# A change to a kernel

A Trainium2 kernel in raw Bass. Each change is traced through the code before it is run; then its result is given, and at the end why.

## The inputs

From the reference program:

~~~python
kernel_name = 'mk_seq_postln_d1_jaxref_r4_80aa3b'
~~~

The reference program's inputs, by name, type and shape:

~~~text
L0_attn_x: float32 [8, 512, 256]
L0_attn_ln1_w: float32 [256]
L0_attn_ln1_b: float32 [256]
L0_attn_Wqk: float32 [64, 256]
L0_attn_bqk: float32 [64]
L0_attn_Wv: float32 [512, 256]
L0_attn_bv: float32 [512]
L0_attn_Wg: float32 [512, 256]
L0_attn_bg: float32 [512]
L0_attn_Wo: float32 [256, 512]
L0_attn_bo: float32 [256]
L0_attn_ln2_w: float32 [256]
L0_attn_ln2_b: float32 [256]
L0_attn_gamma: float32 [4, 64]
L0_attn_beta: float32 [4, 64]
L0_attn_pos_emb: float32 [65]
L0_ffn_Wfc_s: float32 [256, 1024]
L0_ffn_bfc_s: float32 [1024]
L0_ffn_Wproj_s: float32 [1024, 256]
L0_ffn_bproj_s: float32 [256]
L0_ffn_Wr: float32 [256, 8]
L0_ffn_Wfc: float32 [8, 256, 1024]
L0_ffn_bfc: float32 [8, 1024]
L0_ffn_Wproj: float32 [8, 1024, 256]
L0_ffn_bproj: float32 [8, 256]
~~~

## The kernel

This version passes the check below. Parts that the changes do not touch are left out, as marked.

~~~python
from contextlib import ExitStack
import numpy as np
import concourse.bass as bass
from concourse import mybir
F32 = mybir.dt.float32
F32R = mybir.dt.float32r
BF16 = mybir.dt.bfloat16
I32 = mybir.dt.int32
U32 = mybir.dt.uint32
ALU = mybir.AluOpType
ACT = mybir.ActivationFunctionType
AX = mybir.AxisListType.X
P = 128
B, T, D = 8, 512, 256
N = B * T
QK = 64
E = 512
G = 64
MAX_REL = 32
HID = 1024
NE = 8
KD = D // P
KE = E // P
KH = HID // P
TT = T // P
NT = N // P
S = 512
ST = S // P
HS = S // 2
HT = HS // P
SHARED = N // S
FIRST = SHARED - 2
UNITS = (2 * N - NE) // HS + NE
BIG = (UNITS - NE) // 2
SMALL = UNITS - 2 * BIG
assert SMALL >= NE
ROUTED = BIG + SMALL
# ... lines 38 to 44 stand in the diff
RSQRT_SEED = float(0x5F3759DF)
BQK, GQ, GK, BQ, BK, L1W, L1B, BG = 0, 2, 4, 6, 8, 10, 12, 14
NVEC = 18
def is_int(n):
    return isinstance(n, int)
def size(r, small):
    return HT if (r >= BIG if is_int(r) else small) else ST
def tiles(r, small):
    if r >= BIG if is_int(r) else small:
        return BIG * (ST - HT) + r * HT
    return r * ST
def need(engine, sem, n):
    if not is_int(n) or n > 0:
        engine.wait_ge(sem, n)
class Links:
    def __init__(self, engine, sem):
        self.engine, self.sem, self.base, self.k, self.loop = engine, sem, 0, 0, None
# ... lines 62 to 65 left out
    def total(self):
        return self.base + self.k
    def at(self, base):
# ... lines 69 to 94 left out
def build(nc, a, out):
    ctx = ExitStack()
    def sem(name):
        return ctx.enter_context(nc.semaphore(name))
# ... lines 99 to 105 stand in the diff
        ones2 = keep("ones2", [P, P], F32R)
        logits = keep("logits", [P, NT, NE], F32)
        wstage = keep("wstage", [P, 2, KD * HID], F32)
        SHW = 1 - FIRST % 2
# ... lines 110 to 118 left out
        bank = [ctx.enter_context(nc.psum_tensor(f"bank{i}", [P, 512], F32)) for i in range(8)]
        attention(nc, a, locals())
        experts(nc, a, out, locals())
def attention(nc, a, shared):
    ident, ones2, logits = (shared[k] for k in ("ident", "ones2", "logits"))
    wstage, wfc1, wpj1, bpj_raw, bpj = (shared[k] for k in ("wstage", "wfc1", "wpj1", "bpj_raw", "bpj"))
# ... lines 125 to 131 stand in the diff
        pair = lambda n, s: [sb(n + p, s, F32R) for p in "hl"]
        vec = sb("vec", [P, NVEC])
# ... lines 134 to 144 left out
        empty = sb("empty", [P, ROW])
# ... lines 146 to 161 left out
        x1 = sb("x1", [P, TT, D])
        x1T = sb("x1T", [P, KD, T])
        x1h, x1l = pair("x1", [P, KD, T])
        st = sb("st", [P, 2 * TT, 6])
        mean = sb("mean", [P, 2 * TT])
        var, rs, tmp = sb("var", [P, 2 * TT]), sb("rs", [P, 2 * TT]), sb("tmp", [P, 2 * TT])
# ... lines 168 to 180 left out
        filled = sem("slots_emptied")
# ... lines 182 to 192 left out
        x1h_rd, x1l_rd, sh_st, x1_st = (sem(n) for n in ("x1h_ready", "x1l_ready", "parts_stored", "x1_stored"))
        tab_rd, zeroed = sem("tables_ready"), sem("bias_tiles_zeroed")
# ... lines 195 to 200 stand in the diff
        CONSTS = 7
        def stages(b):
            is_main, ahead = (not is_int(b) or b < B), (not is_int(b) or b < B - 1)
            return is_main, ahead, not is_int(b) or 1 <= b <= B, not is_int(b) or 2 <= b <= B + 1
        def steps(engine, step, last_in_loop=B - 1, end=B + 2):
# ... lines 206 to 211 left out
        def bidx(ap, b):
            return ap[bass.ds(b, 1)].rearrange("b p t d -> (b p) t d")
        weights, raws = (wv, wqk, wg, wo), (raw_v, raw_qk, raw_g, raw_o)
        @block.sync
        def _(sp):
            sp.dma_start(x_in[:, :, :], bidx(x_view, 0)).then_inc(ld_x, 16)
            def load(done, *pairs):
                for dst, src in pairs:
                    sp.dma_start(dst, src).then_inc(done, 16)
# ... lines 221 to 227 left out
            sp.dma_start(x_in[:, :, :], bidx(x_view, 1)).then_inc(ld_x, 16)
# ... lines 229 to 234 left out
            def first_parts(n):
                done, dst = (((g_mm, 4 * B), (xTh[:, :, :], xTl[:, :, :])), ((o_mm, 2 * B), (uh[:, 0:KD, :], uh[:, KD:, :])))[n]
                sp.wait_ge(*done)
                sp.wait_ge(sh_st, 32 * (B - 2))
                for q in range(2):
                    sp.dma_start(dst[q].bitcast(F32), XHL[n].rearrange("p (q k n) -> q p k n", q=2, k=KD)[q]).then_inc(ld_xT[n], 16)
            def step(b):
                main, ahead, o, last = stages(b)
                if is_int(b) and b >= B:
                    first_parts(b - B)
                if o:
                    need(sp, res_used, b - 1)
                    sp.dma_start(x_res[:, :, :], bidx(x_view, b - 1)).then_inc(ld_r, 16)
                c = b - 2
# ... lines 249 to 254 stand in the diff
                        sp.dma_start(x_in[:, :, :], bidx(x_view, b + 2)).then_inc(ld_x, 16)
                if main:
                    sp.wait_ge(lql_rd, b + 1)
                    sp.dma_start(lq[0:QK, :].bitcast(F32), qkr[QK:P, 1, :]).then_inc(lq_rd, 16)
                if last:
                    dst = XHL[bass.ds(c, 1)].rearrange("b p n -> (b p) n")
                    sp.wait_ge(x1h_rd, 2 * c + 2)
                    sp.dma_start(dst[:, 0:KD * T], x1h[:, :, :].bitcast(F32).rearrange("p k n -> p (k n)")).then_inc(sh_st, 16)
                    sp.wait_ge(x1l_rd, 2 * c + 2)
# ... lines 264 to 279 stand in the diff
                nc.gpsimd.memset(tile[:, :].bitcast(F32), 0.0).then_inc(zeroed, 1)
            nc.gpsimd.memset(lgT[:, :], 0.0)
            nc.gpsimd.memset(att[:, :, :], 0.0).then_inc(tab_rd, 1)
            pool.wait_ge(ld_s, 16)
            for c in range(2):
                w = (wfc1, wpj1)[c]
                src = wstage[:, c, :].rearrange("p (k n) -> p k n", k=w[0].shape[1])
                nc.gpsimd.tensor_scalar(w[0][:, :, :], src, 1.0, 0.0, ALU.mult, ALU.add).then_inc(split_s, 1)
                pool.wait_ge(split_s, 2 * c + 1)
                nc.gpsimd.tensor_tensor(w[1][:, :, :], src, w[0][:, :, :].bitcast(F32), ALU.subtract).then_inc(split_s, 1)
            pool.wait_ge(split_s, 4)
        @block.scalar
        def _(act):
# ... lines 293 to 304 left out
            def normed(o, i, k, done):
                for t in range(TT):
                    last = nc.scalar.activation(o[:, t, :], i[:, t, :], ACT.Identity, scale=rs[:, k + t:k + t + 1],
                                                bias=shift[:, k + t:k + t + 1])
                last.then_inc(done, 1)
# ... lines 310 to 319 left out
            def step(b):
                main, ahead, o, last = stages(b)
                at = lambda n: is_int(b) and b == n
                def keys():
# ... lines 324 to 326 left out
                    copy(kT[:, :, :].rearrange("p t (o n) -> p t o n", o=2),
                         bank[4][:, :].rearrange("p (t o n) -> p t o n", t=TT, o=2)[:, :, 1:2, :].to_broadcast([P, TT, 2, QK])).then_inc(kT_ev, 1)
# ... lines 329 to 332 left out
                if at(B + 2):
                    beside(7)
                if not is_int(b) or b >= 3:
                    act.wait_ge(lg_mm, b - 2)
# ... lines 337 to 343 stand in the diff
                        act.wait_ge(q_mm, 2 * b + s + 1)
                        need(act, qkr_rd, 2 * (b - 1) + s + 1)
# ... lines 346 to 401 left out
        def _(dve):
            link = Links(dve, dve_own)
            tt = nc.vector.tensor_tensor
            stt = nc.vector.scalar_tensor_tensor
            def norm(o, i, k):
                return nc.vector.tensor_scalar(o, i, mean[:, k:k + 1], rs[:, k:k + 1], ALU.subtract, ALU.mult)
            def rstd(lo, hi):
                moments(nc, link, st[:, lo:hi, :], mean[:, lo:hi], var[:, lo:hi], tmp[:, lo:hi])
                rsqrt(nc, link, rs[:, lo:hi], half[:, lo:hi], var[:, lo:hi], tmp[:, lo:hi])
            def stats(tiles, k, wait=None):
                for t, ap in enumerate(tiles):
                    if wait:
                        wait(t)
                    last = nc.vector.bn_stats(st[:, k + t, :], ap)
                link(last)
            def shifts(lo, hi):
                stt(shift[:, lo:hi], mean[:, lo:hi], -1.0, rs[:, lo:hi], ALU.mult, ALU.mult).then_inc(scale_rd, 1)
            def xT_rest(b):
                for c in range(KD):
                    dve.wait_ge(xTh_rd, 2 * b + c + 1)
                    tt(xTl[:, c, :], xT[:, c, :], xTh[:, c, :].bitcast(F32), ALU.subtract).then_inc(xTl_rd, 1)
            def bias_rows(dst, src):
                link(nc.vector.tensor_copy(dst, src))
                tt(dst[LO:BR], src[LO:BR], dst[LO:BR].bitcast(F32), ALU.subtract).then_inc(tab_rd, 1)
            def beside(*chunks):
                for j in chunks:
                    dve.wait_ge(hh_rd, j + 1)
                    tt(e_hl[j % 4], e_h[j % 2], e_hh[j % 4].bitcast(F32), ALU.subtract).then_inc(hl_rd, 1)
            def step(b):
                main, ahead, o, last = stages(b)
                at = lambda n: is_int(b) and b == n
# ... lines 433 to 449 left out
                if main:
# ... lines 451 to 458 left out
                    stt(heads[:, 1, :], qkr[:, 1, :], vec[:, GK + 1:GK + 2], heads[:, 1, :], ALU.mult, ALU.add).then_inc(heads_rd, 1)
                    stt(heads[:, 0, :], qkr[:, 1, :], vec[:, GQ + 1:GQ + 2], heads[:, 0, :], ALU.mult, ALU.add).then_inc(heads_rd, 1)
                if o:
                    yo = [bank[6 + t // 2][:, t % 2 * D:t % 2 * D + D] for t in range(TT)]
                    dve.wait_ge(ld_r, 16 * b)
                    tt(x_res[:, :, :], x_res[:, :, :], ln2[:, 1:2, :].to_broadcast([P, TT, D]), ALU.add).then_inc(res_rd, 1)
# ... lines 465 to 553 left out
        def _(pe):
# ... lines 555 to 559 left out
            def transposes(src, banks, done):
                for c in range(KD):
                    for t in range(TT):
                        last = tr(bank[banks[c]][:, t * P:(t + 1) * P], src[:, t, c * P:(c + 1) * P], ident[:, :])
                    last.then_inc(done, 1)
            def fc(j):
# ... lines 566 to 570 left out
                rows = slice(j * P, (j + 1) * P)
# ... lines 572 to 591 left out
            def step(b):
                main, ahead, o, last = stages(b)
                c = b - 2
                at = lambda n: is_int(b) and b == n
# ... lines 596 to 653 left out
                def gate():
                    if at(0):
                        pe.wait_ge(wl_rd, 3)
                    for m in range(KE):
                        pe.wait_ge(v_ev, 4 * b + m + 1)
                        rows = slice(m * P, (m + 1) * P)
# ... lines 660 to 685 left out
                if main:
                    pe.wait_ge(kvl_rd, b + 1)
                    pe.wait_ge(lq_rd, 16 * b + 16)
                    for m in range(KE):
# ... lines 690 to 693 left out
                        rows = slice(m * P, (m + 1) * P)
# ... lines 695 to 720 left out
                if at(B + 2):
                    for j in (5, 6, 7):
                        proj(j)
            pe.wait_ge(ld_v0, 32)
            pe.wait_ge(xn_ready, 1)
            transposes(xn, (7, 0), xT_mm)
            pe.wait_ge(tab_rd, 2)
            steps(pe, step, end=B + 3)
STEP_LINKS, BLOCK_LINKS, SMALL_LINKS = 33, 9, 1
def experts(nc, a, out, shared):
    ident, ones2, logits = (shared[k] for k in ("ident", "ones2", "logits"))
# ... lines 732 to 738 stand in the diff
        SHW = shared["SHW"]
        wfc = [[sb(f"wfc0{p}", [P, KD, HID], F32R) for p in "hl"]]
# ... lines 741 to 743 left out
        rows = sb("rows", [P, NT, ROW])
        acc = sb("acc", [P, NT, D])
        xh, xl = [xTh, uh[:, 0:KD, :]], [xTl, uh[:, KD:, :]]
        xb = sb("xb", [P, ST, ROW])
        RING = 4
        h = [sb(f"h{i}", [P, S]) for i in range(2)]
        hh = [sb(f"hh{i}", [P, S], F32R) for i in range(RING)]
        hl = [sb(f"hl{i}", [P, S], F32R) for i in range(RING)]
# ... lines 752 to 760 stand in the diff
        cnt = sb("cnt", [P, 8, NT])
        small_t = sb("small", [P, max(NE * MOST, BIG * NE)])
        n_big, n_small, start_big, start_small = (sb(n, [P, NE]) for n in ("n_big", "n_small", "start_big", "start_small"))
        pos = [sb(f"pos{i}", [P, NT], I32) for i in range(2)]
        owner_f = sb("owner_f", [P, ROUTED])
        owner = sb("owner", [P, ROUTED], I32)
        cst = sb("cst", [P, a["route"].shape[1]])
        tri = sb("tri", [P, 2, P])
        trib = sb("trib", [P, 2, P], BF16)
        st = sb("mst", [P, 2 * TT, 6])
        m_now, r_now, var, tmp = (sb(n, [P, 2 * TT]) for n in ("m_now", "r_now", "mvar", "mtmp"))
        half = sb("mhalf", [P, 2 * TT], I32)
        mean, rs = sb("mmean", [P, NT]), sb("mrs", [P, NT])
# ... lines 774 to 782 stand in the diff
        y_ev, y_out = sem("y_evacuated"), sem("results_scattered")
        cum_rd, tri_rd, st_rd = sem("counts_read"), sem("masks_ready"), sem("statistics_ready")
        meta_rd = sem("slots_meta_ready")
        acc_rd = sem("acc_ready")
        e_rd, both_rd, cum_mm, own_rd = sem("exp_ready"), sem("choices_ready"), sem("counts_product"), sem("owners_ready")
        d_rd, rows_rd = sem("logits_shifted"), sem("rows_ready")
        sent = [[sem(f"rows_sent{i}{k}") for k in range(2)] for i in range(2)]
# ... lines 790 to 801 stand in the diff
        LATE = range(FIRST + ROUTED, SHARED + ROUTED)
        WITH_T = PLAIN[0:4] + [("T", 0)] + PLAIN[4:6] + [("T", 1)] + PLAIN[6:8]
        def side(r):
            return (r + FIRST) % 2
        def uses(r, i):
            return (r - side(i)) * 16
        def buffer(n, i, r):
            return i if r is not None else side(ROUTED) if late(n) else SHW
        def late(n):
# ... lines 811 to 823 stand in the diff
            blocks_fn(FIRST - 1, (FIRST - 1) % 2, FIRST_T, 0, r_next=0)
            blocks_fn(FIRST, side(0), WITH_T, 2, r=0, r_next=1)
            blocks_fn(FIRST + 1, side(1), WITH_T, 0, r=1, r_next=2)
# ... lines 827 to 836 left out
        def _(sp):
            def parts(n, i):
                src = XHL[bass.ds(n, 1)].rearrange("b p (q n) -> (b p) q n", q=2)
                for q, dst in enumerate((xh, xl)):
                    sp.dma_start(dst[i][:, :, :].bitcast(F32).rearrange("p k n -> p (k n)"), src[:, q, :]).then_inc(ld_xT[i], 16)
            sp.dma_start(cst[:, :], a["route"]).then_inc(ld_c, 16)
# ... lines 843 to 849 stand in the diff
            sp.wait_ge(own_rd, 1)
            def expert(r, i, small=False):
                e = sp.value_load(owner[0:1, bass.ds(r, 1)], min_val=0, max_val=NE - 1)
                w = a["wall"][bass.ds(e, 1)].rearrange("e p a n -> (e p) a n")
                for c in range(2):
                    need(sp, w_rd[c], r * 4)
                    sp.dma_start(wstage[:, c, :], w[:, c, :]).then_inc(ld_w[c], 16)
                    if c == 0:
                        if is_int(r) and r == 0:
                            for k in range(2):
                                for part in range(2):
                                    sp.wait_ge(sent[k][part], 16 * NT // 2)
                        need(sp, t_mm, r * 2)
                        need(sp, meta_rd, r)
                        nt = size(r, small)
                        src = xs_view[0][bass.ds(r, 1)] if nt == ST else xs_view[1][bass.ds(r - BIG, 1)]
                        sp.dma_start(xb[:, 0:nt, :], src.rearrange("r p t w -> (r p) t w")).then_inc(ld_xb, 16)
                sp.wait_ge(h_ev, (r + FIRST - 1) * KH)
                sp.dma_start(bfc[i][:, :], a["bfc"][bass.ds(e, 1)].rearrange("e p n -> (e p) n")).then_inc(ld_b[i], 16)
                sp.dma_start(bpj_raw[i][:, :], a["bproj"][bass.ds(e, 1)].rearrange("e p n -> (e p) n")).then_inc(ld_b[i], 16)
# ... lines 870 to 877 left out
            for c in range(2):
                sp.wait_ge(w_rd[c], ROUTED * 4)
                sp.dma_start(wstage[:, c, :], a["wall"][NE][:, c, :]).then_inc(ld_w[c], 16)
            sp.wait_ge(h_ev, LATE[0] * KH - KH)
            w = side(ROUTED)
            sp.dma_start(bfc[w][:, :], a["bfc"][NE]).then_inc(ld_b[w], 16)
            sp.dma_start(bpj_raw[w][:, :], a["bproj"][NE]).then_inc(ld_b[w], 16)
            for n in LATE:
                sp.wait_ge(fc_mm, (n - 1) * KH)
# ... lines 887 to 898 stand in the diff
        @block.gpsimd
        def _(pool):
            pool.wait_ge(pos_rd, 1)
            pool.wait_ge(ld_rows0, 16)
            pool.wait_ge(ld_rows, 16)
            for m, (k, part) in enumerate(((0, range(NT)), (1, range(NT // 2)), (1, range(NT // 2, NT)))):
# ... lines 905 to 921 stand in the diff
                w = (wfc, wpj)[c][side(r)][0][:].rearrange("p k n -> p (k n)")
                n = KD * HID // 4
                for q in range(4):
                    cols = slice(q * n, (q + 1) * n)
                    nc.gpsimd.tensor_scalar(w[:, cols], wstage[:, c, cols], 1.0, 0.0, ALU.mult, ALU.add).then_inc(whi_rd[c], 1)
            for r in range(ROUTED):
                if pool_splits(r + 2, False):
                    weights_hi(r + 2, 0)
# ... lines 930 to 944 stand in the diff
                act.wait_ge(pj_mm, (r + FIRST + 1) * KH)
                act.wait_ge(meta_rd, r + 1)
                need(act, y_out, tiles(r, small) * 16)
                for t in range(size(r, small)):
                    nc.scalar.activation(y[:, t, :], yb[i][t // 2][:, t % 2 * D:t % 2 * D + D], ACT.Copy,
                                         scale=gate[i][:, t:t + 1]).then_inc(y_ev, 1)
            def tokens(n, i, plan, bank0, r=None, r_next=None, small=False):
                w = buffer(n, i, r)
                for k, (kind, j) in enumerate(plan):
# ... lines 954 to 960 left out
                    if j == 0 and (r is not None or late(n)):
                        act.wait_ge(ld_b[w], uses(ROUTED if late(n) else r, w) + 32)
# ... lines 963 to 971 left out
                    if j == 1 and r is not None and not (is_int(r) and r == 0):
                        y_results(r - 1, 1 - i, small)
                    if is_int(n) and (n, j) in NORMS:
                        normed(NORMS[n, j])
            def normed(b):
# ... lines 977 to 983 stand in the diff
            act.wait_ge(d_rd, 1)
            nc.scalar.activation(rt[1][:, :, :], rt[0][:, :, :], ACT.Exp).then_inc(e_rd, 1)
            order(tokens, act)
            for b in range(B - 1):
                if b not in NORMS.values():
                    normed(b)
        @block.vector
        def _(dve):
            link = Links(dve, dve_own)
            tt, ts, stt, red = nc.vector.tensor_tensor, nc.vector.tensor_scalar, nc.vector.scalar_tensor_tensor, nc.vector.tensor_reduce
# ... lines 994 to 996 left out
            def shifted_logits():
                link(red(cnt[:, 0, :], logits[:, :, :], AX, ALU.max))
                tt(rt[0][:, :, :], logits[:, :, :].rearrange("p t e -> p e t"), per_expert(cnt[:, 0, :]), ALU.subtract).then_inc(d_rd, 1)
# ... lines 1000 to 1012 left out
            def gates():
# ... lines 1014 to 1017 left out
                for k in range(2):
                    last = tt(cnt[:, 4 + k, :], cnt[:, 2 + k, :], cnt[:, 7, :], ALU.mult)
# ... lines 1020 to 1028 left out
            def starts():
# ... lines 1030 to 1032 left out
                total = rt[2][:, :, NT - 1]
# ... lines 1034 to 1057 left out
            def slots():
                for k in range(2):
                    link(tt(rt[k][:, :, :], choice[k][:, :, :], rt[2][:, :, :], ALU.mult))
                for k in range(2):
                    last = red(cnt[:, 6 + k, :], over_experts(rt[k][:, :, :]), AX, ALU.add)
                link(last)
                for k in range(2):
                    last = nc.vector.tensor_copy(pos[k][:, :], cnt[:, 6 + k, :])
                last.then_inc(pos_rd, 1)
            def owners():
# ... lines 1068 to 1072 left out
                ts(owner[:, :], owner_f[:, :], -1.0, None, ALU.add).then_inc(own_rd, 1)
            def split_piece(r, i, piece, small):
                c, q = piece // 4, piece % 4
                n = KD * HID // 4
                if q == 0:
                    dve.wait_ge(ld_w[c], r * 16 + 16)
                    dve.wait_ge((fc_mm, pj_mm)[c], (r + FIRST - 1) * KH)
                w = [p[:].rearrange("p k n -> p (k n)")[:, q * n:(q + 1) * n] for p in (wfc, wpj)[c][i]]
                src = wstage[:, c, q * n:(q + 1) * n]
                if pool_splits(r, small):
                    dve.wait_ge(whi_rd[c], (r - BIG - 1) * 4 + q + 1)
                else:
                    link(nc.vector.tensor_copy(w[0], src))
                tt(w[1], src, w[0].bitcast(F32), ALU.subtract).then_inc(w_rd[c], 1)
            def slots_meta(r, i, small):
                nt = size(r, small)
                if not late(r + FIRST):
                    dve.wait_ge(ld_xb, r * 16 + 16)
                    need(dve, y_out, tiles(r - 1, small) * 16)
                    nc.vector.tensor_copy(dest[i][:, 0:nt], xb[:, 0:nt, D])
                    nc.vector.tensor_copy(gate[i][:, 0:nt], xb[:, 0:nt, D + 1]).then_inc(meta_rd, 1)
                dve.wait_ge(ld_b[i], uses(r, i) + 32)
                link(nc.vector.tensor_copy(bpj[i][0:BR, :], bpj_raw[i][:, :]))
                tt(bpj[i][LO:BR, :], bpj_raw[i][LO:BR, :], bpj[i][LO:BR, :].bitcast(F32), ALU.subtract).then_inc(bpj_rd, 1)
            def masks():
                dve.wait_ge(ld_tri, 16)
                nc.vector.tensor_copy(trib[:, :, :], tri[:, :, :]).then_inc(tri_rd, 1)
            beside = {(1, 0): lambda: choose(0), (1, 1): lambda: choose(1), (1, 2): lambda: (masks(), gates()),
                      (1, 4): counts, (1, 5): starts, (1, 6): slots_in_blocks, (1, 7): slots, (2, 0): owners}
# ... lines 1102 to 1129 stand in the diff
                    b, n = batch_rows[0], len(batch_rows) * TT
                    at, now = slice(b % 2 * TT, b % 2 * TT + n), slice(b * TT, b * TT + n)
                    moments(nc, link, st[:, at, :], m_now[:, at], var[:, at], tmp[:, at])
                    rsqrt(nc, link, r_now[:, at], half[:, at], var[:, at], tmp[:, at])
                    nc.vector.tensor_copy(rs[:, now], r_now[:, at])
                    stt(mean[:, now], m_now[:, at], -1.0, r_now[:, at], ALU.mult, ALU.mult).then_inc(st_rd, 1)
            def tokens(n, i, plan, bank0, r=None, r_next=None, small=False):
                for k, (kind, j) in enumerate(plan):
                    cols = slice(0, P * (ST if r is None else size(r, small)))
                    if kind == "T":
                        cols = slice(0, size(r_next, small) * P)
                        dve.wait_ge(xh_rd, r_next * 2 + j + 1)
                        tt(xl[1 - i][:, j, cols], fcb[(bank0 + k) % 4][:, cols], xh[1 - i][:, j, cols].bitcast(F32), ALU.subtract).then_inc(xl_rd, 1)
                        continue
                    dve.wait_ge(hh_rd, n * KH + j + 1)
                    tt(hl[j % RING][:, cols], h[j % 2][:, cols], hh[j % RING][:, cols].bitcast(F32), ALU.subtract).then_inc(hl_rd, 1)
# ... lines 1146 to 1155 stand in the diff
                    if r_next is not None:
                        split_piece(r_next, 1 - i, j, small)
                if r_next is not None:
                    slots_meta(r_next, 1 - i, small)
            def counted(n, *args, small=False, **kw):
# ... lines 1161 to 1164 left out
                else:
                    link.enter(n, FIRST + (BIG + 1 if small else 2), SMALL_LINKS if small else BLOCK_LINKS)
                    tokens(n, *args, small=small, **kw)
                    link.leave()
            loops = [BIG - 3, SMALL - 3]
            shifted_logits()
# ... lines 1171 to 1185 stand in the diff
            mm = nc.tensor.matmul
            def project(n, i, j, r, small):
                w = buffer(n, i, r)
                pe.wait_ge(hl_rd, n * KH + j + 1)
                if j == 0:
# ... lines 1191 to 1194 left out
                    if late(n) and n < LATE[0] + 2:
                        pe.wait_ge(y_ev, tiles(n - FIRST - 1, False))
                    elif late(n):
                        pe.wait_ge(acc_rd, (n - 1 - ROUTED) * ST)
                    elif r is None or (is_int(r) and r < 2):
                        need(pe, acc_rd, (n - 1) * ST)
                    else:
                        pe.wait_ge(y_ev, tiles(r - 1, small))
                    if is_int(n) and n == 2:
                        pe.wait_ge(cum_rd, 1)
                for t in range(ST if r is None else size(r, small)):
# ... lines 1206 to 1210 left out
                    for p, ws in enumerate((1, 0, 0)):
                        last = mm(o, hs[p][:, cols], wpj[w][ws][:, j, :], start=False,
                                  stop=j == KH - 1 and p == 2, skip_group_check=True)
                last.then_inc(pj_mm, 1)
            def tokens(n, i, plan, bank0, r=None, r_next=None, small=False):
                w = buffer(n, i, r)
                before = PLAIN if r is None else FIRST_T if is_int(r) and r == 0 else WITH_T
                for k, (kind, j) in enumerate(plan):
# ... lines 1219 to 1231 left out
                    if kind == "T":
                        if j == 0:
                            pe.wait_ge(ld_xb, r_next * 16 + 16)
                        for t in range(size(r_next, small)):
                            last = nc.tensor.transpose(b[:, t * P:(t + 1) * P], xb[:, t, j * P:(j + 1) * P], ident[:, :])
                        last.then_inc(t_mm, 1)
                        continue
                    if j == 0:
                        if r is None:
                            pe.wait_ge(ld_xT[i], ((n - ROUTED if late(n) else n) - i) * 16 + 32)
                        if late(n):
                            pe.wait_ge(w_rd[0], (ROUTED + 1) * 4)
# ... lines 1244 to 1248 left out
                    for c in range(KD):
                        for p, (ws, xs) in enumerate(((0, xl), (1, xh), (0, xh))):
                            last = mm(b[:, cols], wfc[w][ws][:, c, rows_], xs[i][:, c, cols], start=c == 0 and p == 0,
                                      stop=c == KD - 1 and p == 2)
                    last.then_inc(fc_mm, 1)
                    if is_int(n) and n == 1 and j == 4:
# ... lines 1255 to 1257 left out
                        pe.wait_ge(acc_rd, ST)
                        mm(c[:, 0:NE * NT], trib[:, 0, :], both[:, :], start=True, stop=True)
                        mm(c[:, NE * NT:], trib[:, 1, :], both[:, :], start=True, stop=True).then_inc(cum_mm, 1)
# ... lines 1261 to 1270 left out
            for j in (KH - 2, KH - 1):
                project(LATE[-1], LATE[-1] % 2, j, None, False)
KEY = 0
MOST = N // HS
FULL = KEY + NE
BEFORE = FULL + MOST
BLOCK = BEFORE + NE * NE
TOK = BLOCK + BIG
GO_ON = TOK + NT
def constants():
    route = np.zeros((P, GO_ON + NE * NT), np.float32)
    route[:, KEY:KEY + NE] = NE - np.arange(NE)
    route[:, FULL:FULL + MOST] = HS * np.concatenate([np.arange(0, MOST, 2), np.arange(1, MOST, 2)])
    route[:, BEFORE:BEFORE + NE * NE] = np.tril(np.ones((NE, NE)), -1).reshape(-1)
    route[:, BLOCK:BLOCK + BIG] = np.arange(BIG)
    route[:, TOK:TOK + NT] = np.arange(P)[:, None] + P * np.arange(NT)
    route[:, GO_ON:] = (np.arange(NE * NT) % NT != 0)
    tri = np.stack([np.triu(np.ones((P, P)), 1), np.ones((P, P))], 1).astype(np.float32)
    half = QK // 2
    freq = np.float32(10000.0) ** (-np.arange(half, dtype=np.float32) / np.float32(half))
    angle = (np.arange(T, dtype=np.float32)[:, None] * freq[None, :]).T.astype(np.float64)
# ... lines 1292 to 1298 stand in the diff
    f = {k: np.asarray(v) for k, v in i.items()}
    A, F = "L0_attn_", "L0_ffn_"
    halves = lambda x: np.concatenate([x[..., QK // 2:], x[..., :QK // 2]], -1)
    twice = lambda x, y: np.stack([np.concatenate([x, y]), np.concatenate([halves(x), halves(y)])], 1)
# ... lines 1303 to 1308 left out
    rows = np.zeros((BR, 2, E), np.float32)
# ... lines 1310 to 1333 left out
~~~

## The check

Each version is built for the chip and then run in the instruction-level simulator with its race detector on. The run must end, and the outputs must be finite and agree with the reference within bounds. A version can fail by a data race, a semaphore race, a deadlock, NaN or inf, wrong values, a read of memory that it has not written, or a refusal by the build. The simulator fills memory that was never written with NaN and refuses most reads of bytes that still belong to an earlier tile.

## Change 1, to the kernel above

~~~diff
--- before.py
+++ after.py
@@ -38,7 +38,6 @@
 assert ROUTED % 2 == 0
 SLOTS = UNITS * HS
 ROW = D + 2
-NOWHERE = float(4 * N)
 EPS = 1e-5
 LO = 32
 BR = LO + 1
@@ -99,7 +98,7 @@
     XHL = nc.dram_tensor("x1_parts", (B, P, 2 * KD * T), F32, kind="Internal").ap()
     X1D = nc.dram_tensor("x1_rows", (N, D), F32, kind="Internal").ap()
     XS = nc.dram_tensor("slot_rows", (SLOTS, ROW), F32, kind="Internal").ap()
-    YY = nc.dram_tensor("expert_results", (2 * N, D), F32, kind="Internal").ap()
+    RES = nc.dram_tensor("residual_sums", (N + P, D), F32, kind="Internal").ap()
     with ctx:
         keep = lambda n, s, t: ctx.enter_context(nc.sbuf_tensor("k_" + n, s, t))
         ident = keep("ident", [P, P], F32)
@@ -125,7 +124,7 @@
     xTh, xTl, uh, ld_xT = (shared[k] for k in ("xTh", "xTl", "uh", "ld_xT"))
     fc_mm, h_ev, hh_rd, hl_rd, pj_mm, bank = (shared[k] for k in ("fc_mm", "h_ev", "hh_rd", "hl_rd", "pj_mm", "bank"))
     bfc, SHW = shared["bfc"], shared["SHW"]
-    XHL, X1D, XS = shared["XHL"], shared["X1D"], shared["XS"]
+    XHL, X1D, XS, RES = (shared[k] for k in ("XHL", "X1D", "XS", "RES"))
     with ExitStack() as ctx:
         sb = lambda n, s, t=F32: ctx.enter_context(nc.sbuf_tensor("s_" + n, s, t))
         sem = lambda n: ctx.enter_context(nc.semaphore(n))
@@ -195,6 +194,7 @@
         block = ctx.enter_context(nc.Block())
         x_view = a["x"].rearrange("(b t p) d -> b p t d", b=B, p=P)
         x1_view = X1D.rearrange("(b t p) d -> b p t d", b=B, p=P)
+        res_view = RES[0:N, :].rearrange("(b t p) d -> b p t d", b=B, p=P)
         EMPTYINGS = B - 2
         EMPTY_ROWS = SLOTS // P // EMPTYINGS
         assert EMPTY_ROWS * EMPTYINGS * P == SLOTS
@@ -249,6 +249,7 @@
                 if last:
                     sp.wait_ge(x1_rd, c + 1)
                     sp.dma_start(bidx(x1_view, c), x1[:, :, :]).then_inc(x1_st, 16)
+                    sp.dma_start(bidx(res_view, c), x1[:, :, :]).then_inc(x1_st, 16)
                 if ahead:
                     sp.wait_ge(xn_ready, b + 2)
                     if not is_int(b) or b + 2 < B:
@@ -264,16 +265,17 @@
                     sp.dma_start(dst[:, KD * T:], x1l[:, :, :].bitcast(F32).rearrange("p k n -> p (k n)")).then_inc(sh_st, 16)
                 if is_int(b) and b == 0:
                     sp.wait_ge(ld_c, 16 * CONSTS)
+                    sp.dma_start(RES[N:, :], empty[:, 0:D]).then_inc(filled, 16)
                 if not is_int(b) or b < EMPTYINGS:
-                    dst = XS.rearrange("(q p r) w -> q p r w", p=P, r=EMPTY_ROWS)[bass.ds(b, 1)].rearrange("q p r w -> (q p) r w")
+                    dst = XS.rearrange("(q r p) w -> q p r w", p=P, r=EMPTY_ROWS)[bass.ds(b, 1)].rearrange("q p r w -> (q p) r w")
                     sp.dma_start(dst, empty[:, :].rearrange("p (o w) -> p o w", o=1).to_broadcast([P, EMPTY_ROWS, ROW])).then_inc(filled, 16)
                 if is_int(b) and b == 0:
                     sp.wait_ge(wl_rd, 4)
                     sp.dma_start(wstage[:, :, :], a["wall"][NE]).then_inc(ld_s, 16)
             steps(sp, step, B - 2)
-            sp.wait_ge(x1_st, 16 * B)
+            sp.wait_ge(x1_st, 32 * B)
             sp.wait_ge(sh_st, 32 * B)
-            sp.wait_ge(filled, 16 * EMPTYINGS)
+            sp.wait_ge(filled, 16 * EMPTYINGS + 16)
         @block.gpsimd
         def _(pool):
             for tile in (bv2, bo2, *bpj):
@@ -337,7 +339,7 @@
                     copy(logits[:, bass.ds((b - 3) * TT, TT), :], bank[7][:, :].rearrange("p (t n) -> p t n", t=TT)[:, :, 0:NE]).then_inc(lg_ev, 1)
                 if last:
                     act.wait_ge(scale_rd, b + 2)
-                    need(act, x1_st, 16 * (b - 2))
+                    need(act, x1_st, 32 * (b - 2))
                     normed(x1, z, TT, x1_rd)
                 if main:
                     for s in range(2):
@@ -732,7 +734,7 @@
     wstage, wfc1, wpj1, bfc, bpj_raw, bpj = (shared[k] for k in ("wstage", "wfc1", "wpj1", "bfc", "bpj_raw", "bpj"))
     xTh, xTl, uh, ld_xT = (shared[k] for k in ("xTh", "xTl", "uh", "ld_xT"))
     fc_mm, h_ev, hh_rd, hl_rd, pj_mm, bank = (shared[k] for k in ("fc_mm", "h_ev", "hh_rd", "hl_rd", "pj_mm", "bank"))
-    XHL, X1D, XS, YY = (shared[k] for k in ("XHL", "X1D", "XS", "YY"))
+    XHL, X1D, XS, RES = (shared[k] for k in ("XHL", "X1D", "XS", "RES"))
     with ExitStack() as ctx:
         sb = lambda n, s, t=F32: ctx.enter_context(nc.sbuf_tensor("s_" + n, s, t))
         sem = lambda n: ctx.enter_context(nc.semaphore(n))
@@ -752,9 +754,8 @@
         y = sb("y", [P, ST, D])
         dest = [sb(f"dest{i}", [P, ST], I32) for i in range(2)]
         gate = [sb(f"gate{i}", [P, ST]) for i in range(2)]
-        pairs = [rows[:, :, :].rearrange("p t n -> p (t n)")[:, i * 2 * TT * D:(i + 1) * 2 * TT * D]
-                 for i in range(NT * ROW // (2 * TT * D))] + [wstage[:, 0, :], wstage[:, 1, :]]
-        PAIRS = len(pairs)
+        total_of = [rows[:, :, :].rearrange("p t n -> p (t n)")[:, b * TT * D:(b + 1) * TT * D] if b < FIRST else
+                    acc[:, b * TT:(b + 1) * TT, :].rearrange("p t d -> p (t d)") for b in range(B)]
         rt = [y[:, i, :].rearrange("p (e t) -> p e t", e=NE) for i in range(4)]
         choice = [xb[:, i, 0:NE * NT].rearrange("p (e t) -> p e t", e=NE) for i in range(2)]
         both = sb("both", [P, NE * NT], BF16)
@@ -774,9 +775,8 @@
         fcb, yb = [bank[i] for i in (0, 1, 4, 5)], [bank[2:4], bank[6:8]]
         ld_tri = sem("masks_loaded")
         ld_c, ld_rows, ld_rows0 = sem("route_consts_loaded"), sem("rows_loaded"), sem("first_rows_loaded")
-        ld_acc = sem("acc_loaded")
         ld_w = [sem(f"expert_{n}_loaded") for n in ("fc", "pj")]
-        ld_b, ld_xb, ld_y = [sem(f"expert_biases_loaded{i}") for i in range(2)], sem("slots_loaded"), [sem(f"results_loaded{i}") for i in range(PAIRS)]
+        ld_b, ld_xb, ld_y = [sem(f"expert_biases_loaded{i}") for i in range(2)], sem("slots_loaded"), [sem(f"results_loaded{i}") for i in range(B)]
         whi_rd = [sem(f"expert_{n}_hi_ready") for n in ("fc", "pj")]
         w_rd, bpj_rd = [sem(f"expert_{n}_split") for n in ("fc", "pj")], sem("expert_bias_split")
         t_mm, xh_rd, xl_rd = sem("slots_transposed"), sem("slots_hi_ready"), sem("slots_lo_ready")
@@ -790,12 +790,12 @@
         pos_rd = sem("slots_known")
         dve_own = sem("vector_own2")
         tot_rd, o_rd, o_out = sem("totals_ready"), sem("out_ready"), sem("out_stored")
-        yy_rd, all_rd, last_rd = sem("pairs_summed"), sem("rows_summed"), sem("last_row_ready")
+        last_rd = sem("last_row_ready")
         block = ctx.enter_context(nc.Block())
         x1_view = X1D.rearrange("(t p) d -> p t d", p=P)
         xs_view = (XS[0:BIG * S, :].rearrange("(r t p) w -> r p t w", t=ST, p=P),
                    XS[BIG * S:, :].rearrange("(r t p) w -> r p t w", t=HT, p=P))
-        yy_view = YY.rearrange("(k t p) d -> k p t d", k=2, p=P)
+        res_view = RES[0:N, :].rearrange("(b t p) d -> b p t d", b=B, p=P)
         out_view = out.rearrange("(b t p) d -> b p t d", b=B, p=P)
         PLAIN = [("fc", j) for j in range(KH)]
         FIRST_T = PLAIN[0:6] + [("T", 0), ("T", 1)] + PLAIN[6:8]
@@ -811,13 +811,13 @@
             return is_int(n) and n in LATE
         def pool_splits(r, small):
             return BIG < r <= ROUTED if is_int(r) else small
-        PIECES = [("sum", (0, 1)), ("statistics", (0, 1)), ("rstd", (0, 1)), ("statistics", (2, 3)), ("rstd", (2, 3)),
-                  ("statistics", (4, 5)), ("rstd", (4, 5)), ("sum", (6,)), ("statistics", (6,)),
-                  ("sum", (7,)), ("statistics", (7,)), ("rstd", (6, 7))]
-        AFTER = [(-1, 7), (0, 0), (0, 2), (0, 3), (0, 5), (0, 6)]
+        PIECES = [("sum", (0, 1)), ("statistics", (0, 1)), ("rstd", (0, 1)), ("sum", (2, 3)), ("statistics", (2, 3)),
+                  ("rstd", (2, 3)), ("sum", (4, 5)), ("statistics", (4, 5)), ("rstd", (4, 5)), ("statistics", (6,)), ("rstd", (6,)),
+                  ("statistics", (7,)), ("rstd", (7,))]
+        AFTER = [(-1, 3), (-1, 4), (-1, 5), (-1, 6), (-1, 7), (0, 0), (0, 2), (0, 3), (0, 4), (0, 5), (0, 6)]
         SUMS = {(LATE[-1] + n, j): piece for (n, j), piece in zip(AFTER, PIECES)}
-        NORMS = {(LATE[-1] + n, j): b for b, (n, j) in enumerate([(0, 6)])}
-        POOL_ADDS = (2, 3, 4, 5)
+        NORMS = {(LATE[-1] + n, j): b for b, (n, j) in enumerate([(-1, 7), (0, 0), (0, 2), (0, 3), (0, 6), (0, 7)])}
+        assert len(LATE) == 2 and FIRST == 6
         def order(blocks_fn, engine):
             for n in range(1, FIRST - 1):
                 blocks_fn(n, n % 2, PLAIN, 0)
@@ -843,7 +843,6 @@
             sp.dma_start(tri[:, :, :], a["tri"]).then_inc(ld_tri, 16)
             sp.dma_start(rows[:, 0:ST, 0:D], x1_view[:, 0:ST, :]).then_inc(ld_rows0, 16)
             sp.dma_start(rows[:, ST:, 0:D], x1_view[:, ST:, :]).then_inc(ld_rows, 16)
-            sp.dma_start(acc[:, FIRST * ST:, :], x1_view[:, FIRST * ST:, :]).then_inc(ld_acc, 16)
             for n in range(2, FIRST):
                 sp.wait_ge(fc_mm, (n - 1) * KH)
                 parts(n, n % 2)
@@ -887,12 +886,7 @@
                 parts(n - ROUTED, n % 2)
             sp.wait_ge(y_out, 16 * UNITS * HT)
             for b in range(B):
-                for k in (1, 0):
-                    if b >= PAIRS:
-                        sp.wait_ge(*((o_rd, (b - PAIRS + 1) * TT) if k == 0 else (yy_rd, b - PAIRS + 1)))
-                    src = yy_view[k].rearrange("p (b t) d -> b p t d", t=TT)[b]
-                    sp.dma_start(pairs[b % PAIRS][:, k * TT * D:(k + 1) * TT * D].rearrange("p (t d) -> p t d", t=TT),
-                                 src).then_inc(ld_y[b % PAIRS], 16)
+                sp.dma_start(total_of[b].rearrange("p (t d) -> p t d", t=TT), res_view[b]).then_inc(ld_y[b], 16)
             sp.wait_ge(last_rd, TT)
             sp.dma_start(out_view[B - 1], acc[:, (B - 1) * TT:, :]).then_inc(o_out, 16)
             sp.wait_ge(o_out, 16 * B)
@@ -905,17 +899,18 @@
                 tiles_ = slice(part.start, part.stop)
                 if k:
                     pool.wait_ge(sent[0][m - 1], 16 * len(part))
-                nc.gpsimd.tensor_scalar(rows[:, tiles_, D], cst[:, TOK:TOK + NT][:, tiles_], 1.0, float(k * N), ALU.mult, ALU.add)
+                nc.gpsimd.tensor_scalar(rows[:, tiles_, D], cst[:, TOK:TOK + NT][:, tiles_], 1.0, 0.0, ALU.mult, ALU.add)
                 nc.gpsimd.tensor_scalar(rows[:, tiles_, D + 1], cnt[:, 4 + k, tiles_], 1.0, 0.0, ALU.mult, ALU.add).then_inc(rows_rd, 1)
                 pool.wait_ge(rows_rd, m + 1)
                 for t in part:
                     pool.indirect_dma_start(XS, bass.IndirectOffsetOnAxis(pos[k][:, t:t + 1].bitcast(U32), 0),
                                             rows[:, t, :], None).then_inc(sent[k][2 * t // NT], 16)
             def scatter(r, i):
+                need(pool, y_out, tiles(r, False) * 16)
                 for t in range(size(r, False)):
                     pool.wait_ge(y_ev, tiles(r, False) + t + 1)
-                    pool.indirect_dma_start(YY, bass.IndirectOffsetOnAxis(dest[i][:, t:t + 1].bitcast(U32), 0), y[:, t, :], None,
-                                            bounds_check=2 * N - 1, oob_is_err=False).then_inc(y_out, 16)
+                    pool.indirect_dma_start(RES, bass.IndirectOffsetOnAxis(dest[i][:, t:t + 1].bitcast(U32), 0), y[:, t, :], None,
+                                            bounds_check=N + P - 1, compute_op=ALU.add).then_inc(y_out, 16)
             def weights_hi(r, c):
                 pool.wait_ge(ld_w[c], r * 16 + 16)
                 pool.wait_ge((fc_mm, pj_mm)[c], (r + FIRST - 1) * KH)
@@ -930,15 +925,6 @@
                 scatter(r, side(r))
                 if pool_splits(r + 2, False):
                     weights_hi(r + 2, 1)
-            for b in range(B):
-                sums = pairs[b % PAIRS]
-                pool.wait_ge(ld_y[b % PAIRS], b // PAIRS * 32 + 32)
-                nc.gpsimd.tensor_tensor(sums[:, 0:TT * D], sums[:, 0:TT * D], sums[:, TT * D:], ALU.add).then_inc(yy_rd, 1)
-                if b in POOL_ADDS:
-                    pool.wait_ge(yy_rd, b + 1)
-                    pool.wait_ge(acc_rd, max(FIRST, b + 1) * ST)
-                    nc.gpsimd.tensor_tensor(sums[:, 0:TT * D], sums[:, 0:TT * D], acc[:, b * TT:(b + 1) * TT, :].rearrange("p t d -> p (t d)"),
-                                            ALU.add).then_inc(all_rd, 1)
         @block.scalar
         def _(act):
             def y_results(r, i, small=False):
@@ -977,7 +963,7 @@
                 act.wait_ge(st_rd, [b in rows_ for kind, rows_ in PIECES if kind == "rstd"].index(True) + 1)
                 for t in range(TT):
                     at = b * TT + t
-                    nc.scalar.activation(acc[:, at, :], pairs[b % PAIRS][:, t * D:(t + 1) * D],
+                    nc.scalar.activation(acc[:, at, :], total_of[b][:, t * D:(t + 1) * D],
                                          ACT.Identity, scale=rs[:, at:at + 1], bias=mean[:, at:at + 1]).then_inc(o_rd, 1)
                 act.wait_ge(o_rd, b * TT + TT)
                 act.dma_start(out_view[b], acc[:, b * TT:(b + 1) * TT, :]).then_inc(o_out, 16)
@@ -1102,28 +1088,27 @@
             def shared_result(n, i):
                 dve.wait_ge(pj_mm, (n + 1) * KH)
                 if late(n):
-                    dve.wait_ge(ld_acc, 16)
+                    dve.wait_ge(ld_y[n - ROUTED], 16)
                 for t in range(ST):
-                    tok = bass.ds((n - ROUTED if late(n) else n) * ST + t, 1)
-                    x1 = acc[:, tok, :] if late(n) else rows[:, tok, 0:D]
-                    tt(acc[:, tok, :].rearrange("p o d -> p (o d)"), yb[i][t // 2][:, t % 2 * D:t % 2 * D + D],
-                       x1.rearrange("p o d -> p (o d)"), ALU.add).then_inc(acc_rd, 1)
+                    tok = acc[:, bass.ds((n - ROUTED if late(n) else n) * ST + t, 1), :].rearrange("p o d -> p (o d)")
+                    shared_y = yb[i][t // 2][:, t % 2 * D:t % 2 * D + D]
+                    if late(n):
+                        tt(tok, shared_y, tok, ALU.add).then_inc(acc_rd, 1)
+                    else:
+                        nc.vector.tensor_copy(tok, shared_y).then_inc(acc_rd, 1)
             def total(piece, batch_rows):
                 for b in batch_rows:
-                    sums = pairs[b % PAIRS]
                     if piece == "sum":
-                        dve.wait_ge(yy_rd, b + 1)
-                        if b >= FIRST:
-                            dve.wait_ge(acc_rd, b * TT + TT)
-                        tt(sums[:, 0:TT * D], sums[:, 0:TT * D], acc[:, b * TT:(b + 1) * TT, :].rearrange("p t d -> p (t d)"),
+                        dve.wait_ge(ld_y[b], 16)
+                        tt(total_of[b], total_of[b], acc[:, b * TT:(b + 1) * TT, :].rearrange("p t d -> p (t d)"),
                            ALU.add).then_inc(tot_rd, 1)
                     if piece == "statistics":
-                        if b in POOL_ADDS:
-                            dve.wait_ge(all_rd, POOL_ADDS.index(b) + 1)
+                        if b < FIRST:
+                            dve.wait_ge(tot_rd, b + 1)
                         else:
-                            dve.wait_ge(tot_rd, b + 1 - sum(other < b for other in POOL_ADDS))
+                            dve.wait_ge(acc_rd, b * TT + TT)
                         for t in range(TT):
-                            last = nc.vector.bn_stats(st[:, b % 2 * TT + t, :], sums[:, t * D:(t + 1) * D])
+                            last = nc.vector.bn_stats(st[:, b % 2 * TT + t, :], total_of[b][:, t * D:(t + 1) * D])
                 if piece == "statistics":
                     link(last)
                 if piece == "rstd":
@@ -1146,10 +1131,6 @@
                     if is_int(n) and (n, j) in beside:
                         beside[n, j]()
                     if j == 1 and (r is None or (is_int(r) and r == 0)) and not (is_int(n) and n in (0, LATE[0])):
-                        if is_int(n) and n == 1:
-                            dve.wait_ge(ld_rows0, 16)
-                        if is_int(n) and n == 2:
-                            dve.wait_ge(ld_rows, 16)
                         shared_result(n - 1, 1 - i)
                     if is_int(n) and (n, j) in SUMS:
                         total(*SUMS[n, j])
@@ -1171,15 +1152,12 @@
             probabilities()
             dve.wait_ge(ld_c, 16)
             order(counted, dve)
-            done = len(SUMS)
-            for piece in PIECES[done:done + PIECES[done:].index(("sum", (B - 1,)))]:
-                total(*piece)
             shared_result(LATE[-1], LATE[-1] % 2)
-            for piece in PIECES[-3:]:
+            for piece in PIECES[len(SUMS):]:
                 total(*piece)
             dve.wait_ge(st_rd, [kind for kind, rows_ in PIECES].count("rstd"))
             for t in range((B - 1) * TT, B * TT):
-                ts(acc[:, t, :], pairs[(B - 1) % PAIRS][:, t % TT * D:(t % TT + 1) * D], rs[:, t:t + 1], mean[:, t:t + 1],
+                ts(acc[:, t, :], acc[:, t, :], rs[:, t:t + 1], mean[:, t:t + 1],
                    ALU.mult, ALU.add).then_inc(last_rd, 1)
         @block.tensor
         def _(pe):
@@ -1292,7 +1270,7 @@
     cos, sin = np.cos(angle), np.sin(angle)
     rope = np.stack([np.concatenate([cos] * 4), np.concatenate([-sin, sin] * 2)], 1).astype(np.float32)
     empty = np.zeros((P, ROW), np.float32)
-    empty[:, D] = NOWHERE
+    empty[:, D] = N + np.arange(P)
     return {"route": route, "tri": tri, "rope": rope, "empty": empty, "ident": np.eye(P, dtype=np.float32),
             "ones": np.ones((P, P), np.float32)}
 def layout(i):
~~~

### Trace

1. Hunks in order.
- `NOWHERE` goes.
- DRAM `YY` (2N rows) becomes `RES` (N+P rows).
- Attention takes `RES` and adds `res_view`.
- `x1` is stored twice per batch, both on `x1_st`; the waits become 32 per batch.
- `RES[N:]` is zeroed on `filled`. The emptying view becomes "(q r p)". `filled` ends at 16*EMPTYINGS+16.
- `pairs` becomes `total_of` (`rows` for b<6, `acc` for b=6,7); `ld_y` has B entries; `ld_acc`, `yy_rd`, `all_rd` go.
- `PIECES`, `AFTER`, `NORMS` are new.
- SP drops the acc load and loads `total_of[b]` once per b.
- Pool: the token column has no k*N; the scatter accumulates into `RES` after a `y_out` wait; the summing loop goes.
- ACT `normed` reads `total_of`.
- DVE: `shared_result`, `total`, the removed `ld_rows` waits and the tail change.
- `empty[:, D]` becomes N+p.

2. Sizes. N=4096, S=512, HS=256; UNITS=8184//256+8=39, BIG=15, SMALL=9, ROUTED=24. SHARED=8, FIRST=6, LATE=30,31, so the new assert holds. Scatter tiles: 15*4+9*2=78, and SP waits 16*39*2=16*78. These agree.

3. Could the second `x1` store make `x1_st` ambiguous? Both DMAs for c are issued after `sp.wait_ge(x1_rd, c + 1)`. ACT produces that only after `need(act, x1_st, 32 * (b - 2))`, with b=c+2, thus 32c. At c=0 no wait is needed; at c=1, 32; at c=7, 224. Each wait asks for every earlier increment, with no later pair in flight. The end wait 256 is the complete sum. `RES[0:N]` is therefore initialised before the experts block.

4. The emptying view: 9984/128/6=13 rows, and 6*13*128=9984. Slot s gets partition s%128 of `empty`. Blocks begin at multiples of 256 and `xs_view` is "(r t p)", so the pad in partition p has destination N+p and gate 0. SP waits `ld_c` for 16*CONSTS before both uses of `empty`. `RES[N:, :]` and `empty[:, 0:D]` are both [128,256]. `filled` reaches 16*7=112, the awaited value.

5. Real tokens: `TOK` holds p+128t, so destinations are 0..4095 and pads 4096..4223, within `bounds_check=N + P - 1`. No index is out of bounds. The add is issued from Pool; the Trainium skill's DMA page ties accumulation to SWDGE, so the engine is legal.

6. Are indices unique within one DMA, as the same page demands? A block has one owner expert, and a token chooses an expert once at most; pads differ by p. Unique.

7. Are the adds ordered between blocks? A token's two choices lie in different experts, hence different r. `need(pool, y_out, tiles(r, False) * 16)`: r=0 none; r=1, 64; r=15, 60*16; r=23, 76*16. The count is every earlier tile, and none of r is yet issued. Token sums are safe, order included.

8. Within one r, tiles t are issued without a `y_out` wait between them. Real rows are disjoint there. Pads are not: 9984-8192=1792 slots are pads, so a block with pads in two tiles sends two adds to row N+p. The skill states that nothing orders these and that one add may be lost. The values: the `xb` of a pad is zero, the result is finite, the gate 0, so each adds zero; and SP reads only `RES[0:N]`. The numbers cannot suffer. Formally the overlap remains unordered; whether the detector follows indirect destinations at row level on one queue cannot be settled from the printed lines. The many unordered `XS` scatters show only that it does not flag whole-tensor overlap of these. This stays open.

9. SP's new loads. `rows` holds 32*258=8256 words per partition, and b=5 ends at 6144. Its last readers are the XS scatters; SP waited each `sent[k][part]` to 16*16 at r=0. Earlier `x1` loads were completed before Pool used them. `acc` tiles 24..31 have no earlier user in this block now. `RES` is read after `y_out` reached its full total.

10. Removed `ld_rows0`/`ld_rows` waits on DVE: `shared_result` for n<6 is now only `tensor_copy(tok, shared_y)` from PSUM to `acc`, reading no `rows`. Pool keeps both waits. The copy has the same shape as the former add, and `acc_rd` still rises 4 per block, so PE's `need(pe, acc_rd, (n - 1) * ST)` holds.

11. Late blocks: n=30 maps to b=6, n=31 to b=7; DVE waits `ld_y[6]`, `ld_y[7]`, then adds PSUM to `acc` in place, with one PSUM input. `pj_mm` is waited to 248 and 256.

12. `SUMS` has 11 entries: (30,3) sum 0,1; (30,4) statistics; (30,5) rstd; (30,6),(30,7),(31,0) for 2,3; (31,2),(31,3),(31,4) for 4,5; (31,5),(31,6) for 6. The tail takes two: statistics and rstd of 7. Statistics 6 needs `acc_rd` 28, given by shared_result(30) at (31,1); 7 needs 32, given just before the tail. `tot_rd` runs 1..6.

13. Can DVE at (30,3) deadlock waiting for all scatters? The chain is SP past LATE (`fc_mm` 240, from n=29), Pool scatter 23, ACT y_results(23), `pj_mm` 240 from block 29. DVE writes `hl` of (30,3) before its `SUMS` piece. The call of y_results(23) is in lines left out; it stands at j=2 of block 30, which needs nothing after (30,3). No cycle appears.

14. ACT: NORMS are b=0 at (30,7) needing st_rd 1 from (30,5); b=1 at (31,0); b=2 at (31,2) needing 2 from (31,0); b=3 at (31,3); b=4 at (31,6) needing 3 from (31,4); b=5 at (31,7). Each producer lies earlier. b=6 comes in the final loop, needing 4. `o_rd` rises in order 0..6, so `b * TT + TT` is exact. `acc` of b<6 is overwritten only after the sum that reads it, through `st_rd`.

15. `st` halves: 6 uses 0..3, 7 uses 4..7, consistent with `at`. DVE waits st_rd 5 before the final in-place scale; SP waits `last_rd` 4, and `o_out` gets 7 from ACT plus 1 from SP, 16*8. `wstage` is no longer reused at the end, so its removed summing waits guard nothing.

16. Weighing: initialisation, counts, lifetimes and the late schedule close. The riskiest access is the accumulating scatter into `RES`; real tokens are closed by the new `y_out` wait, while pad rows N+p can overlap between tiles of one block without harming values. The forecast is a pass, with a data race on those spare rows the main alternative.

Verdict before the run: it passes the check (chance of passing: 66 in 100).

### Result

The version failed with a data race.

~~~text
RaceCondition: Single-core race (core 0)
READ(residual_sums) without proper synchronization with prior op WRITE(residual_sums) that updates results_scattered to 1040, but this READ only waited on results_scattered >= 1024. Both are SDMA packets (numbered per (queue, engine) ring, over the whole run, in the order their producers registered them): prior is packet #128 on SWDGE queue 0 (qPoolDynamic) engine 6; current is packet #129 on SWDGE queue 0 (qPoolDynamic) engine 6: same ring (engine 6), but no packet from #128 up to (not including) #129 carries DMB, and a bit on the later packet itself orders nothing before it. Remedy: DMB on t [cut]
Prior Instruction I-3976 :  PL DMACopy out=[dt.float32@residual_sums_set:[[256, 4224], [1, 256]]] in=[dt.float32@s_y_set:[[1024, 128], [1, 256]], dt.uint32@s_dest1_set:[[4, 128], [1, 1]], R[Pool_val_4223_3974]] queue=qPoolDynamic mode=Copy oob_is_err=True cce_op=AluOpType.add single_packet=False ant_dge_precooked=False  update:S[results_scattered]+=16
Current Instruction I-3980 :  PL DMACopy out=[dt.float32@residual_sums_set:[[256, 4224], [1, 256]]] in=[dt.float32@s_y_set+256:[[1024, 128], [1, 256]], dt.uint32@s_dest1_set+1:[[4, 128], [1, 1]], R[Pool_val_4223_3978]] queue=qPoolDynamic mode=Copy oob_is_err=True cce_op=AluOpType.add single_packet=False ant_dge_precooked=False  update:S[results_scattered]+=16
~~~

## Trying a fix

Step 8: 1024 = 64*16 is `tiles(17)`, waited by I-3980 (`s_dest1_set+1`, tile 1); 1040 belongs to I-3976, tile 0. Their pads share `residual_sums` rows N+p. The Remedy is cut. Each add needs its predecessor's completion; the `XS` scatters repeat no row.

~~~diff
--- before.py
+++ after.py
@@ -907,7 +907,7 @@
                                             rows[:, t, :], None).then_inc(sent[k][2 * t // NT], 16)
             def scatter(r, i):
-                need(pool, y_out, tiles(r, False) * 16)
                 for t in range(size(r, False)):
                     pool.wait_ge(y_ev, tiles(r, False) + t + 1)
+                    need(pool, y_out, (tiles(r, False) + t) * 16)
                     pool.indirect_dma_start(RES, bass.IndirectOffsetOnAxis(dest[i][:, t:t + 1].bitcast(U32), 0), y[:, t, :], None,
                                             bounds_check=N + P - 1, compute_op=ALU.add).then_inc(y_out, 16)
~~~

Before each accumulating scatter, Pool now waits for 16 times the number of earlier tiles, so no two adds are in flight and no later increment can fill the count. At r=17 the waits are 1024 and 1040. The issued scatters finish by themselves, so no deadlock cycle arises, and the total stays 1248. The remaining risk is a fault hidden behind this one in the late totals or their left-out partners; a pass is likely. Chance of passing: 84 in 100.

The patched version passed the check.

The pass confirms that an unordered pair of adds within one block was the fault; it names no row, so the pads stay a reading of the code. The patch cures it and adds more order than needed. "Each add needs its predecessor's completion" is too wide: tiles that share no row do not. Their overlap is given up. Separate spare rows for each tile of a block, with the one wait per block put back, would keep it. The patched version was not run on a chip.

## Why change 1 failed

The Trainium skill's DMA page decides the case: an accumulating DMA reads its destination and writes it later, so another access of the same bytes must wait for its semaphore; sharing a ring is not enough.

Before the change, the plain scatters into `YY` gave each choice its own row through `float(k * N)`, and pads carried `NOWHERE`, which `bounds_check` with `oob_is_err=False` dropped. The change gave pads real rows.

On a chip a lost add would touch only rows outside `RES[0:N]`, the part that SP loads, so the output should not suffer (not run).

The trace in hindsight. Step 8 found the place: "two adds to row N+p" with no `y_out` wait between them. It then let harmless values weigh against a check that fails on unordered accesses, whatever their values, and left row-level detection "open".

Its remark on the `XS` scatters was true but settles nothing here. Those go to `pos`, one slot per choice, so they never share a row and show nothing about adds that do.

The printed code was enough to see the hazard, though which blocks hold the pads is decided in lines left out. Pads have only 128 row numbers, so any block with more than 128 pads repeats one across its tiles.

Step 7's ordering between blocks is right, but its one wait per block says nothing of the tiles inside the block; the patched version moves that wait into the `for t` loop. Step 16 ranked the correct race as an alternative only.

To carry over. When a plain scatter becomes an accumulating one, check that scatters in flight together share no row, spare rows for padding included; a zero addend that nobody reads still counts as an unordered access.
